# A change to a kernel

A Trainium2 kernel in raw Bass. Each change is traced through the code before it is run; then its result is given, and at the end why.

## The inputs

From the reference program:

~~~python
kernel_name = 'mk_adj_resnorm_d1_adj_r2_044b35'
_drawn_inputs = setup_inputs
def setup_inputs(seed: int=0):
    np.random.seed(seed)
    _w = jnp.asarray
    def _rec_inputs():
        import jax
        import jax.numpy as jnp
        _gk = jax.random.key(seed)
        x = -0.0005207 + 1.001 * jax.random.normal(jax.random.fold_in(_gk, 1), (4096, 128), jnp.float32)
        _a = jax.random.bernoulli(jax.random.fold_in(_gk, 2), 0.00390625, (4096, 4096))
        adj = _a.astype(jnp.int32)
        return (x, adj)
    x, adj = _rec_inputs()
    def _L0_gnn_setup():
        import jax, jax.numpy as jnp
        import numpy as np
        N = 4096
        IN_F = 128
        OUT_F = 128
        ALPHA = 0.2
        NEG_INF = -1000000000000.0
        def _xavier(key, shape, gain=1.414):
            fan_in, fan_out = (shape[0], shape[1])
            bound = gain * np.sqrt(6.0 / (fan_in + fan_out))
            return jax.random.uniform(key, shape, jnp.float32, -bound, bound)
        key = jax.random.key(seed)
        k1, k2, k3, k4 = jax.random.split(key, 4)
        inp = jax.random.normal(k1, (N, IN_F), jnp.float32)
        adj = jax.random.randint(k2, (N, N), 0, 2, jnp.int32)
        W = _xavier(k3, (IN_F, OUT_F))
        a = _xavier(k4, (2 * OUT_F, 1))
        return {'inp': inp, 'adj': adj, 'W': W, 'a': a}
    _L0_gnn_all = _L0_gnn_setup()
    _L0_gnn_in = {k: v for k, v in _L0_gnn_all.items() if k in ('W', 'a')}
    del _L0_gnn_all
    return {'x': x, 'adj': adj, 'L0_gnn_W': _L0_gnn_in['W'], 'L0_gnn_a': _L0_gnn_in['a']}
def setup_inputs(seed=0):
    import zlib
    import numpy as np
    out = dict(_drawn_inputs(seed))
    spreads = {}
    factors = {}
    for name, (base, spread) in spreads.items():
        noise = np.random.default_rng([zlib.crc32(name.encode()), seed]).standard_normal(out[name].shape)
        drawn = base * np.exp(spread * noise) if base else spread * noise
        out[name] = jnp.asarray(drawn.astype(out[name].dtype))
    for name, factor in factors.items():
        out[name] = (out[name] * factor).astype(out[name].dtype)
    return out
~~~

## The kernel

This version passes the check below.

~~~python
from contextlib import ExitStack
import numpy as np
import concourse.bass as bass
from concourse import mybir
F32 = mybir.dt.float32
BF16 = mybir.dt.bfloat16
I32 = mybir.dt.int32
ALU = mybir.AluOpType
ACT = mybir.ActivationFunctionType
AX = mybir.AxisListType
P = 128
N = 4096
TILES = 8
ROWS = TILES * P
CHUNKS = N // ROWS
STEPS = N // P
PAIR = 2
UNITS = STEPS // PAIR
ADJ_RING = 4
BODY = ADJ_RING
TURNS = UNITS // BODY
MASK_RING = BODY
P_RING = PAIR * BODY
GROUP = 2
GROUPS = TILES // GROUP
GROUPED = 8
WARMING = 9
HSUM_AT = 5
TOTALS_AT = 7
EXP_AT = 1
RESIDUAL_AT, MOMENTS_AT, RESULT_AT = 3, 4, 6
YW = P + 1
HW = P + 2
YS = 132
BANK = 512
SLOT = 256
ALPHA = 0.2
LIFT = 60.0
CUT = float(np.exp(np.float64(LIFT + 1.0)))
STEEP = 1.0e6
EPS = 1e-5
def gat_layer(nc, x_rows, x_cols, packed, adj, out, r_dram):
    with ExitStack() as ctx:
        def sb(name, shape, dt=F32):
            return ctx.enter_context(nc.sbuf_tensor(name, shape, dt))
        def sem(name):
            return ctx.enter_context(nc.semaphore(name))
        xT = sb("xT", [P, N])
        weights = sb("weights", [P, 3 * P + 4])
        wT, a_sb = weights[:, 0:P], weights[:, P:P + 2]
        w_ext, ident = weights[:, P + 2:2 * P + 4], weights[:, 2 * P + 4:3 * P + 4]
        ones_row = sb("ones_row", [1, P])
        ones_sq = sb("ones_sq", [P, P])
        wa = sb("wa", [P, 2])
        wa1_wide = sb("wa1_wide", [P, P])
        halves = sb("halves", [P, N // 2])
        warm = sb("warm", [P, BANK], BF16)
        table_junk = sb("table_junk", [P, 1])
        x_sum_wide = sb("x_sum_wide", [P, P])
        s2 = sb("s2", [P, STEPS])
        s1 = sb("s1", [P, STEPS])
        r_cols = sb("r_cols", [P, STEPS])
        r_turned_sb = sb("r_turned_sb", [STEPS, P])
        part_max = sb("part_max", [P, 1])
        top_one = sb("top_one", [1, 1])
        q_bias = sb("q_bias", [P, 1])
        f_bias = sb("f_bias", [P, 1])
        q = sb("q", [P, STEPS])
        f = sb("f", [P, STEPS])
        r = sb("r", [P, N])
        h_sum = sb("h_sum", [P, P])
        y = sb("y", [P, STEPS * YS])
        adj_ring = sb("adj_ring", [P, ADJ_RING, PAIR, ROWS], I32)
        mask_ring = sb("mask_ring", [P, MASK_RING, PAIR, ROWS], BF16)
        p_ring = sb("p_ring", [P, P_RING, ROWS])
        x_sb = sb("x_sb", [P, 2, ROWS])
        empty = sb("empty", [P, TILES])
        total = sb("total", [P, TILES])
        scale = sb("scale", [P, TILES])
        num = sb("num", [P, ROWS])
        h_new = sb("h_new", [P, ROWS])
        exp_h = sb("exp_h", [P, ROWS])
        part_sum = sb("part_sum", [P, ROWS])
        resid = sb("resid", [P, ROWS])
        stats = sb("stats", [P, TILES, 6])
        moments = sb("moments", [P, TILES, 2])
        eps_col = sb("eps_col", [P, 1])
        sigm_bias = sb("sigm_bias", [P, 1])
        var_eps = sb("var_eps", [P, TILES])
        power = sb("power", [P, TILES])
        rstd = sb("rstd", [P, TILES])
        res = sb("res", [P, 2, ROWS])
        ps = ctx.enter_context(nc.psum_tensor("ps", [P, 8 * BANK], F32))
        def acc(chunk):
            half = (chunk % 2) * 4 * BANK
            return ps[:, half:half + 4 * BANK].rearrange("p (n c) -> p n c", c=SLOT)
        y3 = y[:, :].rearrange("p (t c) -> p t c", c=YS)
        small_bank = ps[:, 3 * BANK:4 * BANK]
        wa_ps = small_bank[:, 0:2]
        top_ps = small_bank[:, 2:3]
        max_ps = small_bank[0:1, P:2 * P]
        s1_ps = ps[:, 0:ROWS]
        r_turned_ps = ps[0:STEPS, 4 * BANK:4 * BANK + P]
        hsum_ps = ps[:, 5 * BANK:5 * BANK + P]
        warm_ps = ps[:, 0:BANK]
        w_landed = sem("w_landed")
        xT_landed = [sem(f"xT_landed{c}") for c in range(CHUNKS)]
        adj_landed = [sem(f"adj_landed{s}") for s in range(ADJ_RING)]
        x_landed = [sem("x_landed0"), sem("x_landed1")]
        stored = [sem("stored0"), sem("stored1")]
        last_stored = sem("last_stored")
        consts_set = sem("consts_set")
        wa_summed = sem("wa_summed")
        wa_copied = sem("wa_copied")
        wa1_spread = sem("wa1_spread")
        xsum_done = sem("xsum_done")
        xsum_spread = sem("xsum_spread")
        s2_copied = sem("s2_copied")
        part_max_done = sem("part_max_done")
        max_turned = sem("max_turned")
        top_found = sem("top_found")
        top_spread = sem("top_spread")
        bias_ready = sem("bias_ready")
        qf_ready = sem("qf_ready")
        s1_summed = sem("s1_summed")
        s1_copied = sem("s1_copied")
        r_cols_raw = sem("r_cols_raw")
        r_cols_cut = sem("r_cols_cut")
        r_turned = sem("r_turned")
        r_rows_ready = sem("r_rows_ready")
        r_stored = sem("r_stored")
        r_landed = sem("r_landed")
        r_raw = sem("r_raw")
        r_ready = sem("r_ready")
        hsum_summed = sem("hsum_summed")
        hsum_copied = sem("hsum_copied")
        h_summed = sem("h_summed")
        h_copied = [sem("h_copied_even"), sem("h_copied_odd")]
        y_first = sem("y_first")
        y_ready = sem("y_ready")
        warm_set = sem("warm_set")
        wa_set = sem("wa_set")
        first_mask = sem("first_mask")
        mask_ready = sem("mask_ready")
        p_ready = sem("p_ready")
        p_used = sem("p_used")
        last_sums = sem("last_sums")
        empty_found = sem("empty_found")
        total_done = sem("total_done")
        scale_ready = sem("scale_ready")
        num_ready = sem("num_ready")
        h_new_ready = sem("h_new_ready")
        exp_ready = sem("exp_ready")
        part_ready = sem("part_ready")
        resid_ready = sem("resid_ready")
        stats_ready = sem("stats_ready")
        moments_ready = sem("moments_ready")
        var_ready = sem("var_ready")
        rstd_ready = sem("rstd_ready")
        res_ready = sem("res_ready")
        last_res_ready = sem("last_res_ready")
        block = ctx.enter_context(nc.Block())
        @block.sync
        def _(sp):
            sp.dma_start(weights[:], packed).then_inc(w_landed, 16)
            for c in range(CHUNKS):
                sp.dma_start(xT[:, c * ROWS:(c + 1) * ROWS], x_cols[:, c * ROWS:(c + 1) * ROWS]).then_inc(xT_landed[c], 16)
            for s in range(ADJ_RING):
                sp.dma_start(adj_ring[:, s], adj[s]).then_inc(adj_landed[s], 16)
            with sp.Fori(1, CHUNKS * TURNS) as turn:
                for s in range(BODY):
                    sp.wait_ge(mask_ready, turn * BODY + (s - ADJ_RING + 1))
                    sp.dma_start(adj_ring[:, s], adj[bass.ds(turn * BODY + s, 1)].rearrange("u p k i -> p (u k) i")
                                 ).then_inc(adj_landed[s], 16)
            for g in range(GROUPS):
                cols = slice(g * GROUP * P, (g + 1) * GROUP * P)
                sp.wait_ge(last_res_ready, g + 1)
                sp.dma_start(out[CHUNKS - 1][:, cols], res[:, (CHUNKS - 1) % 2, cols]).then_inc(last_stored, 16)
            sp.wait_ge(last_stored, 16 * GROUPS)
        @block.gpsimd
        def _(pool):
            for c in range(CHUNKS):
                pool.wait_ge(xT_landed[c], 16)
            width = N // 2
            nc.gpsimd.tensor_tensor(halves[:, 0:width], xT[:, 0:width], xT[:, width:N], ALU.add).then_inc(xsum_done, 1)
            folds = 1
            while width > 1:
                width //= 2
                pool.wait_ge(xsum_done, folds)
                nc.gpsimd.tensor_tensor(halves[:, 0:width], halves[:, 0:width], halves[:, width:2 * width], ALU.add
                                        ).then_inc(xsum_done, 1)
                folds += 1
            pool.wait_ge(xsum_done, folds)
            pool.wait_ge(consts_set, 1)
            nc.gpsimd.tensor_scalar(x_sum_wide[:], ones_sq[:], halves[:, 0:1], None, ALU.mult).then_inc(xsum_spread, 1)
            for c in range(2):
                pool.dma_start(x_sb[:, c], x_rows[c]).then_inc(x_landed[c], 16)
            pool.wait_ge(r_rows_ready, 1)
            pool.dma_start(r_dram, r_turned_sb[:]).then_inc(r_stored, 16)
            pool.wait_ge(r_stored, 16)
            r_line = r_dram.rearrange("t p -> (t p)").unsqueeze(0)
            pool.dma_start(r[:, ROWS:N], r_line[:, ROWS:N].broadcast_to([P, N - ROWS])).then_inc(r_landed, 16)
            pool.wait_ge(qf_ready, 2)
            for c in range(1, CHUNKS):
                t = slice(c * TILES, (c + 1) * TILES)
                pool.wait_ge(h_copied[c % 2], c // 2 + 1)
                if c % 2 == 0:
                    pool.wait_ge(part_max_done, 1)
                nc.gpsimd.tensor_tensor(y3[:, t, 0:P], y3[:, t, 0:P],
                                        f[:, t].unsqueeze(2).broadcast_to([P, TILES, P]), ALU.mult).then_inc(y_ready, 1)
            def rows_of(tensor, tiles):
                return tensor[:, tiles[0] * P:(tiles[-1] + 1) * P]
            def new_h(g, before, tiles):
                t = slice(tiles[0], tiles[-1] + 1)
                pool.wait_ge(scale_ready, g + 1)
                pool.wait_ge(num_ready, g + 1)
                if before:
                    pool.wait_ge(resid_ready, before)
                nc.gpsimd.tensor_tensor(rows_of(h_new, tiles).rearrange("p (n c) -> p n c", c=P),
                                        rows_of(num, tiles).rearrange("p (n c) -> p n c", c=P),
                                        scale[:, t].unsqueeze(2).broadcast_to([P, len(tiles), P]), ALU.mult
                                        ).then_inc(h_new_ready, 1)
            def inverse_deviation(g, before, tiles):
                t = slice(tiles[0], tiles[-1] + 1)
                pool.wait_ge(moments_ready, g + 1)
                nc.gpsimd.tensor_scalar(var_eps[:, t], moments[:, t, 1], EPS, None, ALU.add).then_inc(var_ready, 1)
                pool.wait_ge(var_ready, g + 1)
                if before:
                    pool.wait_ge(res_ready, before)
                nc.gpsimd.tensor_tensor(rstd[:, t], var_eps[:, t], power[:, t], ALU.pow).then_inc(rstd_ready, 1)
            for c in range(CHUNKS - 1):
                new_h(c, c, range(TILES))
                pool.wait_ge(part_ready, c + 1)
                if c + 2 < CHUNKS:
                    pool.dma_start(x_sb[:, c % 2], x_rows[c + 2]).then_inc(x_landed[c % 2], 16)
                inverse_deviation(c, c, range(TILES))
                pool.wait_ge(res_ready, c + 1)
                pool.dma_start(out[c], res[:, c % 2]).then_inc(stored[c % 2], 16)
            groups = [range(g * GROUP, (g + 1) * GROUP) for g in range(GROUPS)]
            for g in range(GROUPS + 1):
                if g < GROUPS:
                    new_h(CHUNKS - 1 + g, CHUNKS - 1, groups[g])
                if g >= 1:
                    inverse_deviation(CHUNKS - 2 + g, CHUNKS - 1, groups[g - 1])
            pool.wait_ge(stored[0], 32)
            pool.wait_ge(stored[1], 16)
        @block.scalar
        def _(act):
            act.wait_ge(consts_set, 1)
            nc.scalar.activation(table_junk[:], eps_col[:], ACT.Exp)
            for c in (1, 3):
                act.wait_ge(h_summed, c + 1)
                nc.scalar.copy(y3[:, c * TILES:(c + 1) * TILES, 0:HW], acc(c)[:, :, 0:HW]).then_inc(h_copied[1], 1)
            act.wait_ge(s2_copied, 1)
            act.wait_ge(bias_ready, 2)
            nc.scalar.activation(f[:], s2[:], ACT.Exp, bias=f_bias[:], scale=ALPHA).then_inc(qf_ready, 1)
            act.wait_ge(s1_summed, 1)
            nc.scalar.activation(r[:, 0:ROWS], s1_ps, ACT.Exp, bias=q_bias[:], scale=-(1.0 - ALPHA)).then_inc(r_raw, 1)
            nc.scalar.activation(q[:], s2[:], ACT.Exp, bias=q_bias[:], scale=1.0 - ALPHA).then_inc(qf_ready, 1)
            act.wait_ge(s1_copied, 1)
            nc.scalar.activation(r_cols[:], s1[:], ACT.Exp, bias=q_bias[:], scale=-(1.0 - ALPHA)).then_inc(r_cols_raw, 1)
            def mask(s, landed, count=1):
                act.wait_ge(adj_landed[s], landed)
                nc.scalar.activation(mask_ring[:, s], adj_ring[:, s], ACT.Sigmoid,
                                     bias=sigm_bias[:], scale=STEEP).then_inc(mask_ready, count)
            def exp_of_h(g, before, tiles):
                cols = slice(tiles[0] * P, (tiles[-1] + 1) * P)
                act.wait_ge(h_new_ready, g + 1)
                if before:
                    act.wait_ge(part_ready, before)
                nc.scalar.activation(exp_h[:, cols], h_new[:, cols], ACT.Exp).then_inc(exp_ready, 1)
            for c in range(CHUNKS):
                for s in range(BODY):
                    unit = c * UNITS + s
                    if unit == 0:
                        act.wait_ge(first_mask, 1)
                        continue
                    if unit >= MASK_RING:
                        act.wait_ge(p_ready, PAIR * (unit - MASK_RING + 1))
                    mask(s, 16 * (c * TURNS + 1), 2 if unit == 1 else 1)
                def turn_of_masks(turn, exp_of=None):
                    for s in range(BODY):
                        act.wait_ge(p_ready, turn * (PAIR * BODY) + PAIR * (s - MASK_RING + 1))
                        mask(s, turn * 16 + 16)
                        if exp_of is not None and s == EXP_AT:
                            exp_of_h(exp_of, exp_of, range(TILES))
                if c >= 1:
                    turn_of_masks(c * TURNS + 1, c - 1)
                with act.Fori(c * TURNS + (2 if c >= 1 else 1), (c + 1) * TURNS) as turn:
                    turn_of_masks(turn)
            nc.scalar.activation(table_junk[:], eps_col[:], ACT.Exp)
            for g in range(GROUPS):
                exp_of_h(CHUNKS - 1 + g, CHUNKS - 1, range(g * GROUP, (g + 1) * GROUP))
        @block.vector
        def _(dve):
            nc.vector.memset(warm[:], 0.0).then_inc(warm_set, 1)
            nc.vector.memset(ones_row[:], 1.0)
            nc.vector.memset(power[:], -0.5)
            nc.vector.memset(ones_sq[:], 1.0)
            nc.vector.memset(sigm_bias[:], -0.5 * STEEP)
            nc.vector.memset(eps_col[:], EPS).then_inc(consts_set, 1)
            dve.wait_ge(wa_summed, 1)
            nc.vector.tensor_copy(wa[:], wa_ps).then_inc(wa_copied, 1)
            dve.wait_ge(wa_copied, 1)
            dve.wait_ge(consts_set, 1)
            nc.vector.tensor_copy(w_ext[:, P:HW], wa[:]).then_inc(wa_set, 1)
            nc.vector.tensor_scalar(wa1_wide[:], ones_sq[:], wa[:, 1:2], None, ALU.mult).then_inc(wa1_spread, 1)
            for c in (0, 2):
                dve.wait_ge(h_summed, c + 1)
                nc.vector.tensor_copy(y3[:, c * TILES:(c + 1) * TILES, 0:HW], acc(c)[:, :, 0:HW]).then_inc(h_copied[0], 1)
            dve.wait_ge(adj_landed[0], 16)
            nc.vector.tensor_scalar(mask_ring[:, 0], adj_ring[:, 0], 0.0, None, ALU.is_gt).then_inc(first_mask, 1)
            dve.wait_ge(h_copied[0], 2)
            dve.wait_ge(h_copied[1], 2)
            nc.vector.tensor_copy(s2[:], y3[:, :, P]).then_inc(s2_copied, 1)
            nc.vector.tensor_copy(s1[:], y3[:, :, YW]).then_inc(s1_copied, 1)
            dve.wait_ge(s2_copied, 1)
            nc.vector.reduce_max(part_max[:], s2[:], AX.X).then_inc(part_max_done, 1)
            dve.wait_ge(max_turned, 1)
            nc.vector.reduce_max(top_one[:], max_ps, AX.X).then_inc(top_found, 1)
            dve.wait_ge(top_spread, 1)
            nc.vector.tensor_scalar(q_bias[:], top_ps, -(1.0 - ALPHA), LIFT, ALU.mult, ALU.add).then_inc(bias_ready, 1)
            nc.vector.tensor_scalar(f_bias[:], top_ps, -ALPHA, None, ALU.mult).then_inc(bias_ready, 1)
            dve.wait_ge(qf_ready, 1)
            nc.vector.tensor_tensor(y3[:, 0:TILES, 0:P], y3[:, 0:TILES, 0:P],
                                    f[:, 0:TILES].unsqueeze(2).broadcast_to([P, TILES, P]), ALU.mult).then_inc(y_first, 1)
            nc.vector.tensor_copy(y3[:, :, P], f[:]).then_inc(y_first, 1)
            dve.wait_ge(r_raw, 1)
            nc.vector.tensor_scalar(r[:, 0:ROWS], r[:, 0:ROWS], CUT, None, ALU.min).then_inc(r_ready, 1)
            dve.wait_ge(r_cols_raw, 1)
            nc.vector.tensor_scalar(r_cols[:], r_cols[:], CUT, None, ALU.min).then_inc(r_cols_cut, 1)
            def weigh(rows, k, q_col):
                m = mask_ring[:, (k // PAIR) % MASK_RING, k % PAIR]
                nc.vector.scalar_tensor_tensor(p_ring[:, k % P_RING], rows, q_col, m, ALU.max, ALU.mult).then_inc(p_ready, 1)
            def totals(c, g, before, tiles):
                a = acc(c)
                t = slice(tiles[0], tiles[-1] + 1)
                nc.vector.tensor_scalar(empty[:, t], a[:, t, P], 0.0, None, ALU.is_equal).then_inc(empty_found, 1)
                dve.wait_ge(empty_found, g + 1)
                nc.vector.scalar_tensor_tensor(total[:, t], empty[:, t], float(N), a[:, t, P], ALU.mult, ALU.add
                                               ).then_inc(total_done, 1)
                dve.wait_ge(total_done, g + 1)
                nc.vector.reciprocal(scale[:, t], total[:, t]).then_inc(scale_ready, 1)
                dve.wait_ge(hsum_copied, 1)
                if before:
                    dve.wait_ge(h_new_ready, before)
                for n in tiles:
                    u = nc.vector.scalar_tensor_tensor(num[:, n * P:(n + 1) * P], h_sum[:], empty[:, n:n + 1], a[:, n, 0:P],
                                                       ALU.mult, ALU.add)
                u.then_inc(num_ready, 1)
            def residual(g, c, tiles):
                cols = slice(tiles[0] * P, (tiles[-1] + 1) * P)
                dve.wait_ge(exp_ready, g + 1)
                dve.wait_ge(x_landed[c % 2], 16 * (c // 2 + 1))
                nc.vector.scalar_tensor_tensor(part_sum[:, cols], exp_h[:, cols], 1.0, x_sb[:, c % 2, cols], ALU.min, ALU.add
                                               ).then_inc(part_ready, 1)
                dve.wait_ge(part_ready, g + 1)
                nc.vector.scalar_tensor_tensor(resid[:, cols], h_new[:, cols], 0.0, part_sum[:, cols], ALU.max, ALU.add
                                               ).then_inc(resid_ready, 1)
            def row_moments(g, tiles):
                dve.wait_ge(resid_ready, g + 1)
                for n in tiles:
                    u = nc.vector.bn_stats(stats[:, n], resid[:, n * P:(n + 1) * P])
                u.then_inc(stats_ready, 1)
                dve.wait_ge(stats_ready, g + 1)
                for n in tiles:
                    u = nc.vector.bn_aggr(moments[:, n], stats[:, n])
                u.then_inc(moments_ready, 1)
            def normalise(c, tiles):
                for n in tiles:
                    cols = slice(n * P, (n + 1) * P)
                    u = nc.vector.tensor_scalar(res[:, c % 2, cols], resid[:, cols], moments[:, n, 0:1], rstd[:, n:n + 1],
                                                ALU.subtract, ALU.mult)
                return u
            for c in range(CHUNKS):
                rows = r[:, c * ROWS:(c + 1) * ROWS]
                if c == 1:
                    dve.wait_ge(r_landed, 16)
                if c == 0:
                    dve.wait_ge(r_ready, 1)
                    dve.wait_ge(qf_ready, 2)
                for k in range(PAIR * BODY):
                    step = c * STEPS + k
                    if step == 0:
                        dve.wait_ge(first_mask, 1)
                    elif step % PAIR == 0:
                        dve.wait_ge(mask_ready, step // PAIR + 1)
                    if step >= P_RING:
                        dve.wait_ge(p_used, step - P_RING + 1)
                    weigh(rows, k, q[:, k:k + 1])
                    if step == 1:
                        dve.wait_ge(r_turned, 1)
                        nc.vector.tensor_copy(r_turned_sb[:], r_turned_ps).then_inc(r_rows_ready, 1)
                    if c == 0 and k == 7:
                        dve.wait_ge(hsum_summed, 1)
                        nc.vector.tensor_copy(h_sum[:], hsum_ps).then_inc(hsum_copied, 1)
                    if c >= 1 and k == TOTALS_AT:
                        dve.wait_ge(p_used, c * STEPS)
                        totals(c - 1, c - 1, c - 1, range(TILES))
                def turn_of_steps(turn, between):
                    for k in range(PAIR * BODY):
                        if k % PAIR == 0:
                            dve.wait_ge(mask_ready, turn * BODY + (c * UNITS + k // PAIR + 1))
                        dve.wait_ge(p_used, turn * (PAIR * BODY) + (c * STEPS + k - P_RING + 1))
                        weigh(rows, k, q[:, bass.ds(turn * (PAIR * BODY) + k, 1)])
                        if between:
                            between(k)
                def last_stages(k):
                    if k == RESIDUAL_AT:
                        residual(c - 1, c - 1, range(TILES))
                    if k == MOMENTS_AT:
                        row_moments(c - 1, range(TILES))
                    if k == RESULT_AT:
                        dve.wait_ge(rstd_ready, c)
                        if c - 1 >= 2:
                            dve.wait_ge(stored[(c - 1) % 2], 16 * ((c - 1) // 2))
                        normalise(c - 1, range(TILES)).then_inc(res_ready, 1)
                if c >= 1:
                    turn_of_steps(1, last_stages)
                with dve.Fori(2 if c >= 1 else 1, TURNS) as turn:
                    turn_of_steps(turn, None)
            c = CHUNKS - 1
            groups = [range(g * GROUP, (g + 1) * GROUP) for g in range(GROUPS)]
            for g in range(GROUPS + 2):
                if g < GROUPS:
                    dve.wait_ge(last_sums, g + 1)
                    totals(c, c + g, c, groups[g])
                if 1 <= g <= GROUPS:
                    residual(c + g - 1, c, groups[g - 1])
                    row_moments(c + g - 1, groups[g - 1])
                if g >= 2:
                    dve.wait_ge(rstd_ready, c + g - 1)
                    if g == 2:
                        dve.wait_ge(stored[c % 2], 16)
                    normalise(c, groups[g - 2]).then_inc(last_res_ready, 1)
        @block.tensor
        def _(pe):
            pe.wait_ge(warm_set, 1)
            for _ in range(WARMING):
                nc.tensor.matmul(warm_ps, warm[:, 0:P], warm[:], start=True, stop=True)
            pe.wait_ge(w_landed, 16)
            nc.tensor.matmul(wa_ps, wT, a_sb, start=True, stop=True).then_inc(wa_summed, 1)
            for _ in range(2):
                nc.tensor.matmul(warm_ps, warm[:, 0:P], warm[:], start=True, stop=True)
            pe.wait_ge(wa_set, 1)
            for c in range(CHUNKS):
                pe.wait_ge(xT_landed[c], 16)
                if c >= 2:
                    pe.wait_ge(h_copied[c % 2], 1)
                for n in range(TILES):
                    t = c * TILES + n
                    m = nc.tensor.matmul(acc(c)[:, n, 0:HW], xT[:, t * P:(t + 1) * P], w_ext, start=True, stop=True)
                m.then_inc(h_summed, 1)
            pe.wait_ge(wa1_spread, 1)
            pe.wait_ge(h_copied[0], 2)
            for half in range(ROWS // BANK):
                cols = slice(half * BANK, (half + 1) * BANK)
                m = nc.tensor.matmul(s1_ps[:, cols], wa1_wide[:], xT[:, cols], start=True, stop=True)
            m.then_inc(s1_summed, 1)
            pe.wait_ge(part_max_done, 1)
            nc.tensor.transpose(max_ps, part_max[:], ident).then_inc(max_turned, 1)
            pe.wait_ge(consts_set, 1)
            pe.wait_ge(top_found, 1)
            nc.tensor.matmul(top_ps, ones_row[:], top_one[:], start=True, stop=True).then_inc(top_spread, 1)
            pe.wait_ge(r_cols_cut, 1)
            nc.tensor.transpose(r_turned_ps, r_cols[:], ident).then_inc(r_turned, 1)
            def add_up(c, k, tiles, y_tile, first):
                for n in tiles:
                    m = nc.tensor.matmul(acc(c)[:, n, 0:YW], p_ring[:, k % P_RING, n * P:(n + 1) * P], y_tile,
                                         start=(first and n % 2 == 0), stop=True, skip_group_check=True)
                return m
            for c in range(CHUNKS):
                if c == 1:
                    pe.wait_ge(hsum_copied, 1)
                if c >= 2:
                    pe.wait_ge(num_ready, c - 1)
                for k in range(PAIR * BODY):
                    if c == 0 and k == 0:
                        pe.wait_ge(y_first, 2)
                        pe.wait_ge(bias_ready, 2)
                        pe.wait_ge(r_raw, 1)
                    pe.wait_ge(p_ready, c * STEPS + k + 1)
                    add_up(c, k, range(TILES), y3[:, k, 0:YW], k == 0).then_inc(p_used, 1)
                    if c == 0 and k == HSUM_AT:
                        pe.wait_ge(xsum_spread, 1)
                        nc.tensor.matmul(hsum_ps, x_sum_wide[:], w_ext[:, 0:P], start=True, stop=True
                                         ).then_inc(hsum_summed, 1)
                if c == 0:
                    pe.wait_ge(y_ready, CHUNKS - 1)
                turns = TURNS - 1 if c == CHUNKS - 1 else TURNS
                with pe.Fori(1, turns) as turn:
                    for k in range(PAIR * BODY):
                        pe.wait_ge(p_ready, turn * (PAIR * BODY) + (c * STEPS + k + 1))
                        add_up(c, k, range(TILES), y[:, bass.ds(turn * (PAIR * BODY * YS) + k * YS, YW)], False
                               ).then_inc(p_used, 1)
            c = CHUNKS - 1
            for k in range(STEPS - PAIR * BODY, STEPS - GROUPED):
                pe.wait_ge(p_ready, c * STEPS + k + 1)
                add_up(c, k, range(TILES), y3[:, k, 0:YW], False).then_inc(p_used, 1)
            for g in range(GROUPS):
                for k in range(STEPS - GROUPED, STEPS):
                    if g == 0:
                        pe.wait_ge(p_ready, c * STEPS + k + 1)
                    m = add_up(c, k, range(g * GROUP, (g + 1) * GROUP), y3[:, k, 0:YW], False)
                m.then_inc(last_sums, 1)
def kernel(x, adj, L0_gnn_W, L0_gnn_a):
    import concourse.bacc as bacc
    from concourse.bass_utils import run_bass_kernel_spmd
    x, adj, W, a = (np.asarray(v) for v in (x, adj, L0_gnn_W, L0_gnn_a))
    v = adj.reshape(CHUNKS, P, TILES, CHUNKS, P, TILES // PAIR, PAIR)
    v = np.ascontiguousarray(v.transpose(0, 3, 5, 4, 6, 2, 1)).reshape(CHUNKS * UNITS, P, PAIR, ROWS)
    arrays = {
        "x_rows": x.reshape(CHUNKS, P, ROWS),
        "x_cols": np.ascontiguousarray(x.reshape(CHUNKS, P, TILES, P).transpose(3, 0, 2, 1)).reshape(P, N),
        "packed": np.concatenate([W.T, a.reshape(2, P)[::-1].T, W, np.zeros((P, 2), np.float32), np.eye(P, dtype=np.float32)], axis=1),
        "adj": v,
    }
    nc = bacc.Bacc("TRN2", target_bir_lowering=False, num_devices=1)
    aps = [nc.dram_tensor(n, list(v.shape), mybir.dt.from_np(v.dtype), kind="ExternalInput").ap() for n, v in arrays.items()]
    out = nc.dram_tensor("out", [CHUNKS, P, ROWS], F32, kind="ExternalOutput").ap()
    r_dram = nc.dram_tensor("r_dram", [STEPS, P], F32, kind="Internal").ap()
    gat_layer(nc, *aps, out, r_dram)
    result = run_bass_kernel_spmd(nc, [arrays], core_ids=[0])
    return result.results[0]["out"].reshape(N, P)
~~~

## The check

Each version is built for the chip and then run in the instruction-level simulator with its race detector on. The run must end, and the outputs must be finite and agree with the reference within bounds. A version can fail by a data race, a semaphore race, a deadlock, NaN or inf, wrong values, a read of memory that it has not written, or a refusal by the build. The simulator fills memory that was never written with NaN and refuses most reads of bytes that still belong to an earlier tile. The race detector takes semaphore waits and drains, with what follows from them, as order. Queue order serves between TensorE's matmuls and transposes, except in the row-tile case below; on another engine it does not order a compute instruction's write after an earlier compute instruction's read, whatever the distance. It also counts as data races, when nothing orders them, two engines on one PSUM bank and 32-partition quadrant, reads included; two matmuls from different row tiles of one tiling mode into one bank and quadrant; and two Pool instructions in which different Q7 cores both read or both write the same 16 partitions, the cores being counted from each operand's start partition. A wait on an engine's compute instruction covers its earlier compute instructions. Most reads of SBUF or PSUM bytes last written under another tensor's name are refused, padding included.

## Change 1, to the kernel above

~~~diff
--- before.py
+++ after.py
@@ -12,6 +12,7 @@
 N = 4096
 TILES = 8
 ROWS = TILES * P
+HALF = ROWS // 2
 CHUNKS = N // ROWS
 STEPS = N // P
 PAIR = 2
@@ -143,6 +144,7 @@
         first_mask = sem("first_mask")
         mask_ready = sem("mask_ready")
         p_ready = sem("p_ready")
+        half_ready = sem("half_ready")
         p_used = sem("p_used")
         last_sums = sem("last_sums")
         empty_found = sem("empty_found")
@@ -193,21 +195,20 @@
             pool.wait_ge(xsum_done, folds)
             pool.wait_ge(consts_set, 1)
             nc.gpsimd.tensor_scalar(x_sum_wide[:], ones_sq[:], halves[:, 0:1], None, ALU.mult).then_inc(xsum_spread, 1)
-            for c in range(2):
-                pool.dma_start(x_sb[:, c], x_rows[c]).then_inc(x_landed[c], 16)
             pool.wait_ge(r_rows_ready, 1)
             pool.dma_start(r_dram, r_turned_sb[:]).then_inc(r_stored, 16)
-            pool.wait_ge(r_stored, 16)
-            r_line = r_dram.rearrange("t p -> (t p)").unsqueeze(0)
-            pool.dma_start(r[:, ROWS:N], r_line[:, ROWS:N].broadcast_to([P, N - ROWS])).then_inc(r_landed, 16)
             pool.wait_ge(qf_ready, 2)
             for c in range(1, CHUNKS):
                 t = slice(c * TILES, (c + 1) * TILES)
                 pool.wait_ge(h_copied[c % 2], c // 2 + 1)
-                if c % 2 == 0:
-                    pool.wait_ge(part_max_done, 1)
                 nc.gpsimd.tensor_tensor(y3[:, t, 0:P], y3[:, t, 0:P],
                                         f[:, t].unsqueeze(2).broadcast_to([P, TILES, P]), ALU.mult).then_inc(y_ready, 1)
+                if c == 1:
+                    pool.wait_ge(r_stored, 16)
+                    r_line = r_dram.rearrange("t p -> (t p)").unsqueeze(0)
+                    pool.dma_start(r[:, ROWS:N], r_line[:, ROWS:N].broadcast_to([P, N - ROWS])).then_inc(r_landed, 16)
+            for c in range(2):
+                pool.dma_start(x_sb[:, c], x_rows[c]).then_inc(x_landed[c], 16)
             def rows_of(tensor, tiles):
                 return tensor[:, tiles[0] * P:(tiles[-1] + 1) * P]
             def new_h(g, before, tiles):
@@ -254,9 +255,11 @@
             act.wait_ge(s2_copied, 1)
             act.wait_ge(bias_ready, 2)
             nc.scalar.activation(f[:], s2[:], ACT.Exp, bias=f_bias[:], scale=ALPHA).then_inc(qf_ready, 1)
+            nc.scalar.activation(q[:], s2[:], ACT.Exp, bias=q_bias[:], scale=1.0 - ALPHA).then_inc(qf_ready, 1)
             act.wait_ge(s1_summed, 1)
-            nc.scalar.activation(r[:, 0:ROWS], s1_ps, ACT.Exp, bias=q_bias[:], scale=-(1.0 - ALPHA)).then_inc(r_raw, 1)
-            nc.scalar.activation(q[:], s2[:], ACT.Exp, bias=q_bias[:], scale=1.0 - ALPHA).then_inc(qf_ready, 1)
+            for half in range(2):
+                cols = slice(half * HALF, (half + 1) * HALF)
+                nc.scalar.activation(r[:, cols], s1_ps[:, cols], ACT.Exp, bias=q_bias[:], scale=-(1.0 - ALPHA)).then_inc(r_raw, 1)
             act.wait_ge(s1_copied, 1)
             nc.scalar.activation(r_cols[:], s1[:], ACT.Exp, bias=q_bias[:], scale=-(1.0 - ALPHA)).then_inc(r_cols_raw, 1)
             def mask(s, landed, count=1):
@@ -321,17 +324,28 @@
             dve.wait_ge(top_spread, 1)
             nc.vector.tensor_scalar(q_bias[:], top_ps, -(1.0 - ALPHA), LIFT, ALU.mult, ALU.add).then_inc(bias_ready, 1)
             nc.vector.tensor_scalar(f_bias[:], top_ps, -ALPHA, None, ALU.mult).then_inc(bias_ready, 1)
-            dve.wait_ge(qf_ready, 1)
-            nc.vector.tensor_tensor(y3[:, 0:TILES, 0:P], y3[:, 0:TILES, 0:P],
-                                    f[:, 0:TILES].unsqueeze(2).broadcast_to([P, TILES, P]), ALU.mult).then_inc(y_first, 1)
-            nc.vector.tensor_copy(y3[:, :, P], f[:]).then_inc(y_first, 1)
-            dve.wait_ge(r_raw, 1)
-            nc.vector.tensor_scalar(r[:, 0:ROWS], r[:, 0:ROWS], CUT, None, ALU.min).then_inc(r_ready, 1)
-            dve.wait_ge(r_cols_raw, 1)
-            nc.vector.tensor_scalar(r_cols[:], r_cols[:], CUT, None, ALU.min).then_inc(r_cols_cut, 1)
             def weigh(rows, k, q_col):
                 m = mask_ring[:, (k // PAIR) % MASK_RING, k % PAIR]
                 nc.vector.scalar_tensor_tensor(p_ring[:, k % P_RING], rows, q_col, m, ALU.max, ALU.mult).then_inc(p_ready, 1)
+            def first_y(tiles):
+                nc.vector.tensor_tensor(y3[:, tiles, 0:P], y3[:, tiles, 0:P],
+                                        f[:, tiles].unsqueeze(2).broadcast_to([P, tiles.stop - tiles.start, P]), ALU.mult
+                                        ).then_inc(y_first, 1)
+            dve.wait_ge(s1_copied, 1)
+            dve.wait_ge(qf_ready, 2)
+            nc.vector.tensor_copy(y3[:, :, P], f[:]).then_inc(y_first, 1)
+            first_y(slice(0, 1))
+            dve.wait_ge(first_mask, 1)
+            for half in range(2):
+                cols = slice(half * HALF, (half + 1) * HALF)
+                dve.wait_ge(r_raw, half + 1)
+                nc.vector.tensor_scalar(r[:, cols], r[:, cols], CUT, None, ALU.min).then_inc(r_ready, 1)
+                dve.wait_ge(r_ready, half + 1)
+                nc.vector.scalar_tensor_tensor(p_ring[:, 0, cols], r[:, cols], q[:, 0:1], mask_ring[:, 0, 0, cols],
+                                               ALU.max, ALU.mult).then_inc((half_ready, p_ready)[half], 1)
+            first_y(slice(1, TILES))
+            dve.wait_ge(r_cols_raw, 1)
+            nc.vector.tensor_scalar(r_cols[:], r_cols[:], CUT, None, ALU.min).then_inc(r_cols_cut, 1)
             def totals(c, g, before, tiles):
                 a = acc(c)
                 t = slice(tiles[0], tiles[-1] + 1)
@@ -376,14 +390,11 @@
                 rows = r[:, c * ROWS:(c + 1) * ROWS]
                 if c == 1:
                     dve.wait_ge(r_landed, 16)
-                if c == 0:
-                    dve.wait_ge(r_ready, 1)
-                    dve.wait_ge(qf_ready, 2)
                 for k in range(PAIR * BODY):
                     step = c * STEPS + k
                     if step == 0:
-                        dve.wait_ge(first_mask, 1)
-                    elif step % PAIR == 0:
+                        continue
+                    if step % PAIR == 0:
                         dve.wait_ge(mask_ready, step // PAIR + 1)
                     if step >= P_RING:
                         dve.wait_ge(p_used, step - P_RING + 1)
@@ -391,9 +402,6 @@
                     if step == 1:
                         dve.wait_ge(r_turned, 1)
                         nc.vector.tensor_copy(r_turned_sb[:], r_turned_ps).then_inc(r_rows_ready, 1)
-                    if c == 0 and k == 7:
-                        dve.wait_ge(hsum_summed, 1)
-                        nc.vector.tensor_copy(h_sum[:], hsum_ps).then_inc(hsum_copied, 1)
                     if c >= 1 and k == TOTALS_AT:
                         dve.wait_ge(p_used, c * STEPS)
                         totals(c - 1, c - 1, c - 1, range(TILES))
@@ -419,6 +427,9 @@
                     turn_of_steps(1, last_stages)
                 with dve.Fori(2 if c >= 1 else 1, TURNS) as turn:
                     turn_of_steps(turn, None)
+                if c == 0:
+                    dve.wait_ge(hsum_summed, 1)
+                    nc.vector.tensor_copy(h_sum[:], hsum_ps).then_inc(hsum_copied, 1)
             c = CHUNKS - 1
             groups = [range(g * GROUP, (g + 1) * GROUP) for g in range(GROUPS)]
             for g in range(GROUPS + 2):
@@ -475,12 +486,18 @@
                 if c >= 2:
                     pe.wait_ge(num_ready, c - 1)
                 for k in range(PAIR * BODY):
+                    tiles = range(TILES)
                     if c == 0 and k == 0:
                         pe.wait_ge(y_first, 2)
                         pe.wait_ge(bias_ready, 2)
-                        pe.wait_ge(r_raw, 1)
+                        pe.wait_ge(r_raw, 2)
+                        pe.wait_ge(half_ready, 1)
+                        add_up(c, k, range(TILES // 2), y3[:, k, 0:YW], True)
+                        tiles = range(TILES // 2, TILES)
+                    if c == 0 and k == 1:
+                        pe.wait_ge(y_first, 3)
                     pe.wait_ge(p_ready, c * STEPS + k + 1)
-                    add_up(c, k, range(TILES), y3[:, k, 0:YW], k == 0).then_inc(p_used, 1)
+                    add_up(c, k, tiles, y3[:, k, 0:YW], k == 0).then_inc(p_used, 1)
                     if c == 0 and k == HSUM_AT:
                         pe.wait_ge(xsum_spread, 1)
                         nc.tensor.matmul(hsum_ps, x_sum_wide[:], w_ext[:, 0:P], start=True, stop=True
~~~

### Trace

1. Hunks in order.
   - `HALF = ROWS // 2` = 512; new semaphore `half_ready`.
   - Pool: the two `x_sb` loads move behind the y scaling. The `r_stored` wait and the broadcast into `r[:, ROWS:N]` move behind the c = 1 scaling. The `part_max_done` wait is dropped.
   - ACT: `q` moves before `r`; `r[:, 0:1024]` is made in two halves from PSUM banks 0 and 1, so `r_raw` reaches 2.
   - DVE: column P of y is written first, then tile 0, then clip and weigh for each half, then y tiles 1..7, then the `r_cols` cut. Step 0 of the main loop is skipped. The `h_sum` copy (bank 5) moves behind the c = 0 `Fori`.
   - PE: k = 0 is split into tiles 0..3 and 4..7; waits are on `r_raw` 2, `half_ready` 1 and, at k = 1, `y_first` 3.

2. Pool, dropped wait. Can the c = 2 scaling touch `y3` tiles 16..23 while DVE still reads them? DVE reads `y3[:, :, P]` and `y3[:, :, YW]`, while Pool touches 0:P only. Pool also holds `wait_ge(qf_ready, 2)`. ACT raises that after `bias_ready` 2, which DVE raises behind `reduce_max(part_max)` and both copies. `top_spread` lies behind `max_turned` too. The order therefore follows from `qf_ready` alone.

3. Pool, moved DMAs. `r_dram` is written by a DMA whose `r_stored` must reach 16 before the broadcast read, and that wait still stands just before it. Waiting on the semaphore is what the Trainium skill's DMA page requires for a DMA that reads another's output. The reader of `r[:, 1024:]` is DVE at c = 1, behind `r_landed` 16. `x_sb` slots 0 and 1 are read in `residual` behind `x_landed[c % 2]` at 16 for c = 0 and 1. The next load into slot 0 follows `part_ready` 1, hence after the first landing. Both counts, 16 and 32, have one DMA in flight at a time.

4. Pool progress. It waits for `r_rows_ready`, raised by DVE at step 1 behind `r_turned`. PE raises `r_turned` before its k = 0, behind `r_cols_cut`. DVE raises `r_cols_cut` after the two halves and `first_y(1..8)`, which wait only for ACT and DVE. `hsum_summed` needs `xsum_spread`, which precedes all this on Pool. PE's `y_ready` 3 needs Pool steps behind `r_rows_ready`, `qf_ready`, `h_copied` and `r_stored`. No cycle appears.

5. ACT. `q` reads `s2` and `q_bias`; `s2_copied` 1 and `bias_ready` 2 stand above. The `r` halves read `s1_ps` after `s1_summed`, raised on the last of the two matmuls, and matmuls complete in order. The ranges are 0:512 (bank 0) and 512:1024 (bank 1), both fp32 reads within the tensor. Pool and DVE both wait for `qf_ready` 2, meaning f and q are both done.

6. DVE, the y writes. Does `tensor_copy(y3[:, :, P], f[:])` overwrite a column that the `s2` copy may still read? Queue order would not cover it, but `dve.wait_ge(s2_copied, 1)` before `reduce_max` does, and the new `s1_copied` wait covers the later copy as well. The odd chunks' ACT writes are behind `h_copied[1]` 2. `first_y(slice(0, 1))` has shape [P, 1, P] against `f[:, 0:1]` broadcast to [P, 1, P]. It touches 0:P only, not column P. The counts are column 1, tile 0 2, tiles 1..7 3.

7. DVE, the two halves. Half 0: `r_raw` 1, clip in place, `r_ready` 1, then weigh `p_ring[:, 0, 0:512]` and raise `half_ready` to 1. Half 1: `r_raw` 2, clip 512:1024, `r_ready` 2, weigh, `p_ready` to 1. `q` is behind `qf_ready` 2, and `mask_ring[:, 0, 0]` behind `first_mask` 1. The operands are SBUF with the same dtypes as `weigh`. All start at partition 0, so no quadrant question arises.

8. DVE main loop. At c = 0, step 0 is skipped. Step 1 reads all of `rows`, and `r_ready` 2 has been waited for. It reads `mask_ring[:, 0, 1]`, covered by `first_mask`, and raises `p_ready` to 2. Step 2 waits for `mask_ready` 2, which ACT gives with its count of 2 for unit 1. At turn 1, k = 0, it waits for `p_used` 0 + 8 + 0 − 8 + 1 = 1, raised by PE's tiles 4..7. `p_ready` after c = 0 is still 32, so ACT's mask waits keep their meaning.

9. PE, k = 0. It waits for `y_first` 2 (column P and tile 0), `bias_ready` 2, `r_raw` 2 and `half_ready` 1. Tiles 0..3 write banks 0 and 1 with start at n = 0 and 2. Does ACT still read those banks? `r_raw` 2 covers both reads. DVE's reads of `top_ps` in bank 3 are behind `bias_ready` 2, and the even copies behind `h_copied[0]` 2. The stationary operand is `p_ring[:, 0, 0:512]`, while DVE may be writing 512:1024: disjoint. The moving operand is y columns 0..128, while `first_y` writes from column 132: disjoint.

10. After `p_ready` 1, tiles 4..7 go to banks 2 and 3, start at n = 4 and 6. `first` is still `k == 0`, so each bank is cleared once, and the odd tiles overwrite on cleared bits. `then_inc(p_used)` sits on the last matmul, after all eight. k = 1 waits for `y_first` 3, so tile 1 is scaled; k = 2..7 follow it. Later c leave `tiles` as `range(TILES)`, re-set each k.

11. The `h_sum` copy. Can the delay lock PE and DVE? DVE finishes steps 1..31 with `p_used` up to 24 needed, all raised by PE at c = 0, where nothing waits for `hsum_copied`. The copy's `hsum_summed` comes at k = 5. PE at c = 1 then waits for `hsum_copied` before writing banks 4..7, so bank 5 is not shared. The read of `r_turned_ps` in bank 4 is earlier on DVE and is covered by the same wait. `totals` at c = 1, k = 7 comes after the copy.

12. Bank 4 write by the transpose: ACT's read of `acc(3)` must be over. PE waits for `r_cols_cut`, which DVE raises after its `h_copied[1]` 2 wait. The `r_cols` cut is in place behind `r_cols_raw`.

13. Weighing: no fault was found. The riskiest new access is PE's early half matmul at k = 0, in banks that ACT just read and beside DVE writes to the same ring slot. `pe.wait_ge(r_raw, 2)`, `half_ready` 1 and `y_first` 2 close it. The forecast is a pass.

Verdict before the run: it passes the check (chance of passing: 94 in 100).

### Result

The version passed the check.

## Why change 1 passed

A near version failed with a data race:

~~~text
RaceCondition: Single-core race (core 0)
READ(x_sb) without proper synchronization with prior op WRITE(x_sb) that updates x_landed0 to 32, but this READ only waited on x_landed0 >= 16. The prior op is SDMA packets on SWDGE queue 0 (qPoolDynamic) engines 0,1,2,3,4,5,6,7,8,9,10,11,12,13,14,15 (#4 on engine 0).
Prior Instruction I-160 :  PL DMACopy out=[dt.float32@x_sb_set:[[2048, 128], [1, 1024]]] in=[dt.float32@x_rows_set:[[1024, 128], [1, 1024]]] queue=qPoolDynamic mode=Copy oob_is_err=True cce_op=AluOpType.bypass single_packet=False ant_dge_precooked=False  update:S[x_landed0]+=16
[cut]
~~~

From that version to this one:

~~~diff
--- before.py
+++ after.py
@@ -196,6 +196,4 @@
             pool.wait_ge(consts_set, 1)
             nc.gpsimd.tensor_scalar(x_sum_wide[:], ones_sq[:], halves[:, 0:1], None, ALU.mult).then_inc(xsum_spread, 1)
-            for c in range(2):
-                pool.dma_start(x_sb[:, c], x_rows[c]).then_inc(x_landed[c], 16)
             pool.wait_ge(r_rows_ready, 1)
             pool.dma_start(r_dram, r_turned_sb[:]).then_inc(r_stored, 16)
~~~

The place that could most easily have broken is the moved load of `x_sb`. `residual` waits `dve.wait_ge(x_landed[c % 2], 16 * (c // 2 + 1))`, which is 16 for chunks 0 and 1 and 32 for chunks 2 and 3. That fits exactly one load per chunk. This version has one early load per slot, now after the y scaling. The reload of `x_rows[c + 2]` stands behind `pool.wait_ge(part_ready, c + 1)`.

The near version kept the loop `for c in range(2):` at its old place as well, so each slot was loaded twice before any reader. The second load into slot 0 takes `x_landed0` to 32, while the first reader waits for 16. That is what the message reports; I-160 is likely that second load. The load of `x_rows[2]` would then end at 48, although chunk 2 waits for 32, so its wait could pass before its data landed (not run).

The rule comes from the message and from the Trainium skill's DMA page: a wait on a DMA's semaphore covers that DMA only at its full count, and two DMAs in flight on one semaphore can fill each other's count. Removing the two early lines restores the counts. The broadcast keeps `pool.wait_ge(r_stored, 16)` before it.

On a chip. No chip run of this version is shown, and a pass in the simulator leaves that open.

The trace in hindsight. Step 3 decided it: `x_sb` slots 0 and 1 are read behind `x_landed[c % 2]` at 16 for c = 0 and 1, and in the near version the last load into each slot before those reads ends at 32. Recounted, the other deciding numbers hold: `mask_ready` 2 at step 2, `p_used` 1 at turn 1 with k = 0, `p_used` 24 at step 31, `y_first` 3, and y tile 1 starting at column 132. Steps 9 and 13 are wrong on one point: PE's k = 0 matmuls do not run beside DVE's write of `p_ring[:, 0, 512:1024]` or beside `first_y(slice(1, TILES))`. PE has already passed `pe.wait_ge(r_cols_cut, 1)` for the transpose before k = 0, and DVE raises `r_cols_cut` after both, as step 4 itself lists, so that wait orders them and the disjointness is not needed. The pass settles the doubts on the dropped `part_max_done` wait, the half matmuls at k = 0 and the late `h_sum` copy, as far as the simulator goes. No step rested on left-out lines.

To carry over. When a DMA load is moved, check that its old copy is gone, and recount how many loads raise each slot's semaphore before every reader's wait value.
